# A change to a kernel

A Trainium2 kernel in raw Bass. Each change is traced through the code before it is run; then its result is given, and at the end why.

## The inputs

From the reference program:

~~~python
kernel_name = 'mk_rec_standalone_d1_rec_r8_469b24'
~~~

The reference program's inputs, by name, type and shape:

~~~text
r_dense: float32 [2048, 13]
r_sparse: int32 [2048, 26]
L0_rec_embed_tables: float32 [26, 12500, 32]
L0_rec_att_w_w: float32 [32, 8]
L0_rec_att_w_b: float32 [8]
L0_rec_att_d_w: float32 [8, 1]
L0_rec_att_d_b: float32 [1]
L0_rec_fin_w: float32 [45, 1]
L0_rec_fin_b: float32 [1]
~~~

## The kernel

This version passes the check below. Parts that the changes do not touch are left out, as marked.

~~~python
from contextlib import ExitStack
import concourse.bass as bass
from concourse import mybir
P = 128
G = 4
COL_TILES = 4
PAIRS_C = 4
PAIRS_G = COL_TILES * PAIRS_C
TILE = P // COL_TILES
GROUPS_B = 8
ROWS_G = P // GROUPS_B
PAIRS_B = GROUPS_B * PAIRS_G
RING = 4
HIDDEN = 6
BATCH = 4
ROWS_SP = 32
SP_FIELD = 24
TILES_SP = (1, 2, 2, 1)
PLACED = 2
SP_PLACE = 21
SP_FIRST = 13
LOOK = (3, 9, 15, 19)
CHUNKS = 7
CHUNK_ROWS = 14
PART_ROWS = CHUNKS * CHUNK_ROWS
CHUNK_DT = mybir.dt.float16
PARTS = 2
HALVES = (slice(0, 4), slice(4, 7))
TILE_FIELDS = (1, 2, 4, 5, 6, 8, 9, 10, 11, 13, 14, 16, 18, 20, 22)
TILE_FIELDS_LAST = tuple(range(1, 13))
ONEHOTS = 3
CHUNK_BLOCKS = 4
CHUNK_FIELDS = {0: 1, 1: 6, 2: 11, 3: 17}
SPLIT_FIELD = {2: 4, 3: 8}
DMA_SCRATCH = 8192
DIRECT_LAST = 21
FINALS_HOME_FIELD, LATE_EXP_FIELD, LATE_SUMS_FIELD = 2, 3, 5
FIRST_FIELDS = 13
def layout(n_fields, n_dense):
    at, cols = 0, {}
    for name, width in (("offset", n_fields), ("w", TILE), ("fin", GROUPS_B * TILE), ("d", 2 * TILE), ("bias_a", 1),
                        ("bias_s", 1), ("dense_w", n_dense), ("fin_b", 1), ("ident", P),
                        ("look_chunk", CHUNKS), ("look_row", CHUNK_ROWS)):
        cols[name] = slice(at, at + width)
        at += width
    return cols, at
def attention_fm(nc, dense, sparse, tables, params, look_index, sp_index, chunk_numbers, out):
    f32, i32, f32r = mybir.dt.float32, mybir.dt.int32, mybir.dt.float32r
    ALU, ACT, AX = mybir.AluOpType, mybir.ActivationFunctionType, mybir.AxisListType
    B, F = sparse.shape
    assert P * CHUNKS <= 2 ** 11
    V, D = tables.shape[1:]
    N_DENSE = dense.shape[1]
    T = B // P
    QUADS = T // G
    PAIRS = F * (F - 1) // 2
    GROUPS = -(-PAIRS // PAIRS_G)
    BANKS = -(-GROUPS // GROUPS_B)
    FULL = BANKS - 1
    LAST = PAIRS - (GROUPS - 1) * PAIRS_G
    LAST_C = -(-LAST // COL_TILES)
    EARLY_PAIRS = FULL * PAIRS_B
    END_GROUPS = GROUPS - FULL * GROUPS_B
    WIDTH = (GROUPS - 1) * PAIRS_G + LAST_C * COL_TILES
    COPIES = F - 1
    LOOKS = len(LOOK)
    assert P * PART_ROWS >= V and P * PART_ROWS - V <= V and LOOK[-1] < F - 1 and CHUNK_ROWS * D <= PAIRS_C * P
    TILES_Q = LOOKS * G
    TILES = QUADS * TILES_Q
    assert len(TILE_FIELDS) + 1 == TILES_Q and len(TILE_FIELDS_LAST) == TILES_Q - G and CHUNK_BLOCKS == LOOKS
    def place_of(tile):
        return tile // TILES_Q, tile % TILES_Q // G, tile % G
    def tiles_beside(q, f):
        if f == 0:
            return list(range(G)) if q == 0 else []
        at = G + q * TILES_Q
        fields = TILE_FIELDS + (F,) if q < QUADS - 1 else TILE_FIELDS_LAST
        return [at + k for k, beside in enumerate(fields) if beside == f and at + k < TILES]
# ... lines 79 to 83 left out
    SHARED_LAST = next(f for f in range(F) if f * (f + 1) // 2 >= (GROUPS_B + 1) * PAIRS_G) - 3
# ... lines 85 to 90 left out
    def taken_before(tile):
        return max([t + 1 for t in range(tile) if look_bank[t] == look_bank[tile]], default=0)
    def gathers_of(f):
        if f in LOOK:
            return 0
        return G - PLACED if f == SP_FIELD else G
    PLACED_COLS = slice((G - PLACED) * D, G * D)
# ... lines 98 to 107 left out
    PIECES = len(pieces)
    def pieces_before_field(f):
        return sum(1 for piece in pieces if piece[0] < f)
    def pieces_through_group(g):
        return sum(1 for piece in pieces if piece[1] < (g + 1) * PAIRS_G)
    def groups_of(f):
        first, end = f * (f - 1) // 2 // PAIRS_G, f * (f + 1) // 2 // PAIRS_G
        return list(range(first, GROUPS if f == F - 1 else end)) if f else []
    batch_ends = [gr for gr in range(GROUPS) if gr == GROUPS - 1 or
                  gr % BATCH == BATCH - 1 and gr < FULL * GROUPS_B or
                  gr == GROUPS - 4]
    assert groups_of(F - 1) == [GROUPS - 3, GROUPS - 2, GROUPS - 1] and groups_of(F - 2) == [GROUPS - 4]
    BATCHES = len(batch_ends)
    def batches_through_group(gr):
        return 1 + sum(1 for end in batch_ends if end < gr)
    def place(gr):
        return gr % BATCH * 2 + gr % GROUPS_B // BATCH
    EARLY_FIELD = 1 + next(f for f in range(F) if FULL * GROUPS_B in groups_of(f))
    assert EARLY_FIELD < F - 1
    def pairs_c(gr):
        return PAIRS_C if gr < GROUPS - 1 else LAST_C
    def turned_by_dve(q, f):
        return f == F - 1 or q == QUADS - 1 and f >= DIRECT_LAST
# ... lines 131 to 133 left out
    with ctx:
        def sb(name, shape, dt=f32):
            return ctx.enter_context(nc.sbuf_tensor(name, shape, dt))
        def psum(name, shape):
            return ctx.enter_context(nc.psum_tensor(name, shape, f32))
        def sem(name):
            return ctx.enter_context(nc.semaphore(name))
# ... lines 141 to 148 left out
        sp_rows = sb("sp_rows", [T, P], i32)
        look_parts = sb("look_parts", [P, LOOKS, CHUNKS, PARTS, CHUNK_ROWS * D], f32r)
        index = sb("index", [QUADS * LOOKS * G, P], i32)
        index_chunk = sb("index_chunk", [QUADS * LOOKS * G, P], CHUNK_DT)
# ... lines 153 to 157 left out
        look_i = sb("look_i", [P, LOOKS, T])
        look_mask = sb("look_mask", [P, LOOKS, T, CHUNK_ROWS])
        onehot = sb("onehot", [P, ONEHOTS, CHUNKS, P], f32r)
        look_masked = sb("look_masked", [P, D, CHUNK_ROWS])
        emb_t = sb("emb_t", [P, COPIES, P])
        ring = sb("ring", [P, RING, PAIRS_C, COL_TILES, P])
# ... lines 164 to 166 left out
        score, final = (shared[:, 2 * PAIRS_C * P + i * G * WIDTH:2 * PAIRS_C * P + (i + 1) * G * WIDTH].rearrange(
            "p (g e) -> p g e", g=G) for i in range(2))
        raw_group = {0: 2, 1: 0, 2: 2}
        raw = [ring[:, raw_group[n]:raw_group[n] + 2].rearrange("p r c j b -> p (r c j b)")[:, 0:PART_ROWS * D]
               if n in raw_group else shared[:, 0:PART_ROWS * D] for n in range(LOOKS)]
        raw = [cut.rearrange("p (c x) -> p c x", c=CHUNKS) for cut in raw]
        expd = score[:, :, 0:PAIRS]
        wrap, moved = (score[:].rearrange("p g e -> p (g e)")[:, i * T * F:(i + 1) * T * F].rearrange(
# ... lines 175 to 189 left out
        feats = sb("feats", [P, T, N_DENSE])
        feats_w = score[:].rearrange("p g e -> p (g e)")[:, 2 * T * F:2 * T * F + T * N_DENSE].rearrange("p (t n) -> p t n", n=N_DENSE)
        linear = sb("linear", [P, T])
        linear_b = sb("linear_b", [P, T])
        logit = sb("logit", [P, T])
        decay = sb("decay", [P, T])
        decay1 = sb("decay1", [P, T])
        prob = sb("prob", [P, T])
        turned = [psum(f"turned{i}", [P, PAIRS_C, P]) for i in range(2)]
        first = [psum(f"first{i}", [P, PAIRS_C * P]) for i in range(2)]
        sums_s = psum("sums_s", [P, PAIRS_C * P])
        sums_f = psum("sums_f", [P, PAIRS_C * P])
        back = psum("back", [P, PAIRS_C, P])
        back_end = first[1][:].rearrange("p (c b) -> p c b", b=P)
        assert GROUPS % 2 == 1
        looked_own = psum("looked_own", [P, PAIRS_C * P])
        looked_rows = [bank[:, 0:CHUNK_ROWS * D] for bank in (looked_own[:], back[:].rearrange("p c b -> p (c b)"))]
        chunk_first = first[0][:, 0:G * P]
        chunk_here = [turned[i][:, 2, 0:CHUNKS] for i in range(2)]
        ids_first_in = sem("ids_first_in")
        ids_in = sem("ids_in")
        offsets_in = sem("offsets_in")
        par_in = sem("par_in")
        feats_in = sem("feats_in")
        rows_steps = sem("rows_steps")
        rows_first_ready = sem("rows_first_ready")
        rows_ready = sem("rows_ready")
        sp_ids_in = sem("sp_ids_in")
        sp_steps = sem("sp_steps")
        sp_rows_ready = sem("sp_rows_ready")
        sp_gathered = [sem(f"sp_gathered{i}") for i in range(sum(TILES_SP))]
        placed_gathered = sem("placed_gathered")
        placed = sem("placed")
        gathered = [sem(f"gathered{f}") for f in range(F)]
        transposed = sem("transposed")
        turned_made = sem("turned_made")
        look_table_in = [sem(f"look_table_in{n}") for n in range(len(LOOK))]
        look_table_first_in = sem("look_table_first_in")
        look_high_made = [sem(f"look_high_made{n}") for n in range(len(LOOK))]
        look_low_made = [sem(f"look_low_made{n}") for n in range(len(LOOK))]
        spread_made = sem("spread_made")
        chunk_first_spread = sem("chunk_first_spread")
        index_in = sem("index_in")
        index_steps = sem("index_steps")
        index_chunk_made = sem("index_chunk_made")
        chunk_numbers_home = sem("chunk_numbers_home")
        chunk_of_first_in = sem("chunk_of_first_in")
        chunk_of_in = [sem(f"chunk_of_in{i}") for i in range(CHUNK_BLOCKS)]
        chunk_here_made = sem("chunk_here_made")
        look_id_steps = sem("look_id_steps")
        look_mask_made = sem("look_mask_made")
        onehot_made = sem("onehot_made")
        looked = sem("looked")
        look_masked_done = sem("look_masked_done")
        look_summed = sem("look_summed")
        pieces_done = sem("pieces_done")
        first_done = sem("first_done")
# ... lines 247 to 276 left out
        def scores_in_bank(places):
            return back[:].rearrange("p c (e g j) -> p e g c j", g=G, j=COL_TILES)[:, places]
        def finals_in_bank(places, bank):
            return bank.rearrange("p c (j e g) -> p e g c j", e=GROUPS_B, g=G)[:, places]
        every = slice(0, GROUPS_B)
        end_whole = slice(0, GROUPS_B, 2)
        end_last = slice(place(GROUPS - 1), place(GROUPS - 1) + 1)
        assert END_GROUPS == BATCH + 1
        def pairs_of(tile, gr, n):
            cut = tile[:, :, gr * PAIRS_G:(gr + n) * PAIRS_G]
            return cut.rearrange("p g (e c j) -> p e g c j", c=PAIRS_C, j=COL_TILES)
        def chunk_numbers_of(block, n=1):
            rows = chunk_numbers[block:block + n].rearrange("k x -> (k x)").unsqueeze(0)
            return rows.broadcast_to((P, n * G * P))
        def ends_early_bank(q, gr):
            return q == QUADS - 1 and gr == FULL * GROUPS_B - 1
        block = ctx.enter_context(nc.Block())
        @block.sync
        def _(sp):
            by_tile = sparse.rearrange("(p t) f -> p t f", t=T)
            sp.dma_start(ids[:, 0:G], by_tile[:, 0:G]).then_inc(ids_first_in, 16)
            sp.dma_start(ids[:, G:], by_tile[:, G:]).then_inc(ids_in, 16)
            sp.dma_start(index[:], look_index).then_inc(index_in, 16)
            sp.dma_start(sp_ids[:], sp_index).then_inc(sp_ids_in, 16)
            stacked = tables.rearrange("f v d -> (f v) d")
            def load_table(n):
                rows_n = stacked[LOOK[n] * V:LOOK[n] * V + P * PART_ROWS].rearrange(
                    "(p c i) d -> p c (i d)", p=P, c=CHUNKS)
                if n == 0:
                    sp.dma_start(raw[n][:, HALVES[0]], rows_n[:, HALVES[0]]).then_inc(look_table_first_in, 16)
                    sp.dma_start(raw[n][:, HALVES[1]], rows_n[:, HALVES[1]]).then_inc(look_table_in[n], 16)
                else:
                    sp.dma_start(raw[n], rows_n).then_inc(look_table_in[n], 16)
            load_table(0)
            load_table(1)
            sp.wait_ge(sp_rows_ready, 1)
            tiles = 0
            for q in range(QUADS):
                for i in range(PLACED - TILES_SP[q], PLACED):
                    t = q * G + G - PLACED + i
                    for p in range(0, P, ROWS_SP):
                        if tiles == 0 and p == P // 4:
                            sp.wait_ge(look_low_made[0], len(HALVES))
                            load_table(2)
                        if tiles == 0 and p == P // 2:
                            sp.wait_ge(linear_steps, 3)
                            sp.wait_ge(look_low_made[1], len(HALVES))
                            load_table(3)
                        _, at = nc.values_load_multi_w_load_instructions(
                            sp_rows[t:t + 1, p:p + ROWS_SP], engines=(mybir.EngineType.SP,), min_val=0,
                            max_val=F * V - 1, skip_runtime_bounds_check_because="rows are clamped to their table")
                        for k in range(ROWS_SP):
                            sp.dma_start(emb_placed[p + k:p + k + 1, q, i * D:(i + 1) * D],
                                         stacked[bass.ds(at[k], 1), :]).then_inc(sp_gathered[tiles], 16)
                    tiles += 1
            sp.wait_ge(prob_done, 1)
            sp.dma_start(out.rearrange("(p t) -> p t", t=T), prob[:]).then_inc(stored, 16)
            sp.wait_ge(stored, 16)
        @block.gpsimd
        def _(pool):
            stacked = tables.rearrange("f v d -> (f v) d")
            pool.wait_ge(rows_first_ready, 1)
            for q in range(QUADS):
                for f in range(F):
                    if q == 0 and f == FIRST_FIELDS:
# ... lines 342 to 352 left out
                    for g in range(gathers_of(f)):
                        if q == 0 and f < FIRST_FIELDS:
                            row, at = rows_first[:, g, f:f + 1], f * V * D
                        else:
                            row, at = rows[:, q * G + g, f:f + 1], 0
                        pool.indirect_dma_start(
                            emb[:, f, g * D:(g + 1) * D], None, stacked, bass.IndirectOffsetOnAxis(ap=row, axis=0),
                            element_offset=at,
                        ).then_inc(gathered[f], 16)
        @block.tensor
        def _(pe):
            ident = par[:, cols["ident"]]
            w = par[:, cols["w"]]
            fin = par[:, cols["fin"]].rearrange("p (e r) -> p e r", e=GROUPS_B)
            d_sel = par[:, cols["d"]].rearrange("p (e r) -> p e r", e=2)
            pe.wait_ge(par_in, 16)
            pe.wait_ge(spread_made, 1)
            pe.wait_ge(index_chunk_made, 1)
            for g in range(G):
                row = spread[:, g:g + 1].broadcast_to((QUADS * LOOKS * G, P))
                mm = nc.tensor.matmul(chunk_first[:, g * P:(g + 1) * P], row, index_chunk[:], start=True, stop=True)
            mm.then_inc(chunk_first_spread, 1)
            for q in range(QUADS):
                def look_up(tile):
                    of, n, g = place_of(tile)
                    made = (look_high_made[n], look_low_made[n])
                    pe.wait_ge(onehot_made, tile + 1)
                    if taken_before(tile):
                        pe.wait_ge(look_masked_done, taken_before(tile))
                    if look_bank[tile] and q:
                        pe.wait_ge(score_end_done, q)
                    for k in range(PARTS):
                        for c in range(CHUNKS):
                            if of == 0 and g == 0 and c in (HALVES[0].start, HALVES[1].start):
                                pe.wait_ge(made[k], 1 if c == 0 else 2)
                            mm = nc.tensor.matmul(looked_rows[look_bank[tile]], onehot[:, tile % ONEHOTS, c, :],
                                                  look_parts[:, n, c, k, :], start=c == 0 and k == 0,
                                                  stop=c == CHUNKS - 1 and k == PARTS - 1)
                    mm.then_inc(looked, 1)
                def beside(f):
                    for tile in tiles_beside(q, f):
                        look_up(tile)
                def first_products(gr):
                    pe.wait_ge(pieces_done, q * PIECES + pieces_through_group(gr))
                    if gr >= 2:
                        pe.wait_ge(relu_done, q * GROUPS + (gr - 1))
                    if gr == 1 and q:
                        pe.wait_ge(final_done, q * BANKS)
                    n = pairs_c(gr)
                    for j in range(COL_TILES):
                        mm = nc.tensor.matmul(first[gr % 2][j * TILE:(j + 1) * TILE, 0:n * P], w,
                                              ring[:, gr % RING, 0:n, j, :], start=True, stop=True)
                    mm.then_inc(first_done, 1)
                def final_products(gr):
                    n, e = gr // GROUPS_B, gr % GROUPS_B
                    if e == 0 and n:
                        pe.wait_ge(second_f_done, q * FULL + n)
                    row = fin[:, place(gr), :]
                    for j in range(COL_TILES):
                        mm = nc.tensor.matmul(sums_f[j * TILE:(j + 1) * TILE, 0:pairs_c(gr) * P], row,
                                              ring[:, gr % RING, 0:pairs_c(gr), j, :], start=e == 0,
                                              stop=e == GROUPS_B - 1 or gr >= GROUPS - 2, skip_group_check=True)
                    mm.then_inc(finals_done, 1)
                def score_products(batch):
                    first_gr, end = batch_ends[batch - 1] + 1 if batch else 0, batch_ends[batch]
                    n = first_gr // GROUPS_B
                    pe.wait_ge(relu_done, q * GROUPS + (end + 1))
                    if first_gr % GROUPS_B == 0 and n:
                        pe.wait_ge(second_s_done, q * BANKS + n)
                    for gr in range(first_gr, end + 1):
                        tile, half = place(gr) // 2, place(gr) % 2
                        cut = slice(0, pairs_c(gr) * P)
                        mm = nc.tensor.matmul(sums_s[tile * TILE:(tile + 1) * TILE, cut], d_sel[:, half, :],
                                              hidden[:, gr % HIDDEN, cut], start=half == 0,
                                              stop=half == 1 or gr >= FULL * GROUPS_B, skip_group_check=True)
                    mm.then_inc(scores_done, 1)
                def finals_back(n):
                    if n < FULL:
                        pe.wait_ge(second_f_done, q * FULL + (n + 1))
                        if n:
                            pe.wait_ge(score_done, q * FULL + n)
                        else:
                            pe.wait_ge(look_masked_done, shared_through[q])
                    else:
                        pe.wait_ge(second_f_end_done, q + 1)
                    home = back if n < FULL else back_end
                    for c in range(PAIRS_C):
                        mm = nc.tensor.transpose(home[:, c, :], second_f[:, c * P:(c + 1) * P], ident)
                    mm.then_inc(back_f_done, 1)
                def scores_back(n):
                    pe.wait_ge(second_s_done, q * BANKS + (n + 1))
                    if n < FULL:
                        pe.wait_ge(final_done, q * BANKS + (n + 1))
                    for c in range(PAIRS_C):
                        mm = nc.tensor.transpose(back[:, c, :], second_s[:, c * P:(c + 1) * P], ident)
                    mm.then_inc(back_s_done, 1)
# ... lines 449 to 475 left out
                score_products(BATCHES - 1)
                final_products(GROUPS - 1)
                scores_back(FULL)
                beside(F)
                finals_back(FULL)
        @block.scalar
        def _(act):
            act.dma_start(par[:, cols["offset"]], params[:, cols["offset"]]).then_inc(offsets_in, 16)
            rest = slice(cols["offset"].stop, params.shape[1])
            act.dma_start(par[:, rest], params[:, rest]).then_inc(par_in, 16)
            act.dma_start(feats[:], dense.rearrange("(p t) n -> p t n", t=T)).then_inc(feats_in, 16)
            act.wait_ge(index_chunk_made, 1)
            act.dma_start(chunk_numbers.rearrange("k (r p) -> (k r) p", p=P), index_chunk[:]
                          ).then_inc(chunk_numbers_home, 16)
            def make_high(n, part):
                act.wait_ge(look_table_first_in if n == 0 and part == 0 else look_table_in[n], 16)
                nc.scalar.activation(look_parts[:, n, HALVES[part], 0, :], raw[n][:, HALVES[part]], ACT.Copy
                                     ).then_inc(look_high_made[n], 1)
            make_high(0, 0)
            make_high(0, 1)
            act.wait_ge(chunk_numbers_home, 16)
            act.dma_start(chunk_of[:, 1:].rearrange("p n b -> p (n b)"), chunk_numbers_of(1, LOOKS - 1)
                          ).then_inc(chunk_of_first_in, 16)
            act.wait_ge(par_in, 16)
            make_high(1, 0)
            make_high(1, 1)
            for q in range(QUADS):
                def relu_group(gr):
                    act.wait_ge(first_done, q * GROUPS + (gr + 1))
                    if gr >= HIDDEN:
                        act.wait_ge(scores_done, q * BATCHES + batches_through_group(gr - HIDDEN))
                    cut = slice(0, pairs_c(gr) * P)
                    nc.scalar.activation(hidden[:, gr % HIDDEN, cut], first[gr % 2][:, cut], ACT.Relu,
                                         bias=par[:, cols["bias_a"]]).then_inc(relu_done, 1)
                def copy_finals(n):
                    act.wait_ge(finals_done, q * GROUPS + (n + 1) * GROUPS_B)
                    if n:
                        act.wait_ge(back_f_done, q * BANKS + n)
                    nc.scalar.activation(second_f[:], sums_f[:], ACT.Copy).then_inc(second_f_done, 1)
                def copy_scores(n):
                    act.wait_ge(scores_done, q * BATCHES + batches_through_group(min((n + 1) * GROUPS_B, GROUPS) - 1))
                    if n:
                        act.wait_ge(back_s_done, q * BANKS + n)
                    nc.scalar.activation(second_s[:], sums_s[:], ACT.Identity,
                                         bias=par[:, cols["bias_s"]]).then_inc(second_s_done, 1)
                def exponentiate_late(of):
                    act.wait_ge(max_done, of + 1)
                    for g in range(G):
                        nc.scalar.activation(expd[:, g, EARLY_PAIRS:], score[:, g, EARLY_PAIRS:PAIRS], ACT.Exp,
                                             bias=neg_max[:, g:g + 1],
                                             accum_out=late[:, 0, g:g + 1]).then_inc(late_exp_done, 1)
                        if g == 1:
                            act.wait_ge(rise_done, of + 1)
                            nc.scalar.activation(fade[:], rise[:], ACT.Exp).then_inc(fade_done, 1)
                def finals_home(n, of=q):
                    act.wait_ge(back_f_done, of * BANKS + (n + 1))
                    whole = GROUPS_B if n < FULL else END_GROUPS - 1
                    mv = nc.scalar.activation(pairs_of(final, n * GROUPS_B, whole),
                                              finals_in_bank(every, back[:]) if n < FULL else finals_in_bank(end_whole, back_end), ACT.Copy)
                    if n == FULL:
                        end = final[:, :, (GROUPS - 1) * PAIRS_G:].rearrange("p g (c j) -> p g c j", j=COL_TILES)
                        mv = nc.scalar.activation(end, finals_in_bank(end_last, back_end)[:, 0, :, 0:LAST_C, :], ACT.Copy)
                    mv.then_inc(final_done, 1)
                def scores_home(n):
                    act.wait_ge(back_s_done, q * BANKS + (n + 1))
                    nc.scalar.activation(pairs_of(score, n * GROUPS_B, GROUPS_B), scores_in_bank(every),
                                         ACT.Copy).then_inc(score_done, 1)
                def exponentiate_early():
                    act.wait_ge(early_max_done, q + 1)
                    for g in range(G):
                        nc.scalar.activation(expd[:, g, 0:EARLY_PAIRS], score[:, g, 0:EARLY_PAIRS], ACT.Exp,
                                             bias=neg_max_early[:, g:g + 1],
                                             accum_out=early[:, 0, g:g + 1]).then_inc(early_exp_done, 1)
                def place_rows():
                    act.wait_ge(placed_gathered, (QUADS * PLACED - sum(TILES_SP)) * 16)
                    for i in range(sum(TILES_SP[:q]), sum(TILES_SP[:q + 1])):
                        act.wait_ge(sp_gathered[i], P * 16)
                    nc.scalar.activation(emb[:, SP_FIELD, PLACED_COLS], emb_placed[:, q, :], ACT.Copy
                                         ).then_inc(placed, 1)
                def load_chunks(n):
                    block = (q + 1) * LOOKS + n
                    if block < QUADS * LOOKS:
                        act.wait_ge(onehot_made, (block - LOOKS + 1) * G)
                        act.dma_start(chunk_of[:, n], chunk_numbers_of(block)).then_inc(chunk_of_in[n], 16)
                def copy_turned(f):
                    if (q, f) in copies:
                        act.wait_ge(transposed, q * F + (f + 1))
                        if q or f > 1:
                            act.wait_ge(pieces_done, q * PIECES + pieces_before_field(2 if f == 2 else f - 1))
                        nc.scalar.activation(turned[f % 2][:, 0, :], emb_t[:, f, :], ACT.Copy).then_inc(turned_made, 1)
                copy_turned(1)
                for f in range(1, F):
                    if f == SP_PLACE:
                        place_rows()
                    copy_turned(f + 1)
                    if q and f == FINALS_HOME_FIELD:
                        finals_home(FULL, q - 1)
                    if q and f == LATE_EXP_FIELD:
                        exponentiate_late(q - 1)
                    for n in range(LOOKS):
                        if f == CHUNK_FIELDS[n]:
                            load_chunks(n)
                    if q == 0:
                        for n in range(2, LOOKS):
                            for part in range(len(HALVES)):
                                if f == SPLIT_FIELD[n] - 1:
                                    make_high(n, part)
                    done = groups_of(f)
                    for gr in done:
                        relu_group(gr)
                        if gr == done[-1] and f == EARLY_FIELD:
                            exponentiate_early()
                        if gr % GROUPS_B == GROUPS_B - 1:
                            copy_finals(gr // GROUPS_B)
                        if gr and gr % GROUPS_B == 0 and not ends_early_bank(q, gr - 1):
                            finals_home(gr // GROUPS_B - 1)
                            copy_scores(gr // GROUPS_B - 1)
                            scores_home(gr // GROUPS_B - 1)
                        if ends_early_bank(q, gr):
                            copy_scores(FULL - 1)
                            finals_home(FULL - 1)
                            scores_home(FULL - 1)
                copy_scores(FULL)
                if q < QUADS - 1:
                    act.wait_ge(finals_done, (q + 1) * GROUPS)
                    act.wait_ge(back_f_done, q * BANKS + FULL)
                    nc.scalar.activation(second_f[:], sums_f[:], ACT.Copy).then_inc(second_f_end_done, 1)
                else:
                    finals_home(FULL)
                    exponentiate_late(q)
            act.wait_ge(logit_done, 1)
            nc.scalar.activation(decay[:], logit[:], ACT.Exp, scale=-1.0).then_inc(decay_done, 1)
        @block.vector
        def _(dve):
            dve.wait_ge(ids_first_in, 16)
            nc.vector.tensor_scalar(clamped[:, 0:G, 0:FIRST_FIELDS], ids[:, 0:G, 0:FIRST_FIELDS], float(-V), float(V - 1),
                                    ALU.max, ALU.min).then_inc(rows_steps, 1)
            dve.wait_ge(rows_steps, 1)
            nc.vector.tensor_scalar(wrap[:, 0:G, 0:FIRST_FIELDS], clamped[:, 0:G, 0:FIRST_FIELDS], 0.0, float(V),
# ... lines 615 to 620 left out
            dve.wait_ge(index_in, 16)
            nc.vector.tensor_scalar(index_clamped[:], index[:], float(-V), float(V - 1), ALU.max, ALU.min
                                    ).then_inc(index_steps, 1)
            dve.wait_ge(index_steps, 1)
            nc.vector.tensor_scalar(index_wrap[:], index_clamped[:], 0.0, float(V), ALU.is_lt, ALU.mult
                                    ).then_inc(index_steps, 1)
            dve.wait_ge(index_steps, 2)
            nc.vector.scalar_tensor_tensor(index_part[:], index_clamped[:], -0.5 * (CHUNK_ROWS - 1), index_wrap[:],
                                           ALU.add, ALU.add).then_inc(index_steps, 1)
            dve.wait_ge(index_steps, 3)
            nc.vector.tensor_scalar(index_wrap[:], index_part[:], 1.0 / CHUNK_ROWS, 2.0 ** 23, ALU.mult, ALU.add
                                    ).then_inc(index_steps, 1)
            dve.wait_ge(index_steps, 4)
# ... lines 634 to 636 left out
            dve.wait_ge(sp_ids_in, 16)
            nc.vector.tensor_scalar(sp_clamped[:], sp_ids[:], float(-V), float(V - 1), ALU.max, ALU.min
                                    ).then_inc(sp_steps, 1)
            dve.wait_ge(sp_steps, 1)
            nc.vector.tensor_scalar(sp_wrap[:], sp_clamped[:], 0.0, float(V), ALU.is_lt, ALU.mult).then_inc(sp_steps, 1)
            dve.wait_ge(sp_steps, 2)
            nc.vector.scalar_tensor_tensor(sp_rows[:], sp_clamped[:], float(SP_FIELD * V), sp_wrap[:], ALU.add, ALU.add
                                           ).then_inc(sp_rows_ready, 1)
            def make_onehot(tile, f):
                of, n, g = place_of(tile)
                numbers, here = chunk_of[:, n, g * P:(g + 1) * P], chunk_here[f % 2]
                if of == 0 and n == 0:
                    dve.wait_ge(chunk_first_spread, 1)
                    numbers, here = chunk_first[:, g * P:(g + 1) * P], par[:, cols["look_chunk"]]
                elif of == 0:
                    dve.wait_ge(chunk_of_first_in, 16)
                else:
                    dve.wait_ge(chunk_of_in[n], of * 16)
                if tile >= ONEHOTS:
                    dve.wait_ge(looked, tile - ONEHOTS + 1)
                shape = (P, CHUNKS, P)
                nc.vector.tensor_tensor(onehot[:, tile % ONEHOTS], numbers.unsqueeze(1).broadcast_to(shape),
                                        here.unsqueeze(2).broadcast_to(shape), ALU.is_equal).then_inc(onehot_made, 1)
            def make_low(n, part):
                dve.wait_ge(look_high_made[n], part + 1)
                nc.vector.tensor_tensor(look_parts[:, n, HALVES[part], 1, :], raw[n][:, HALVES[part]],
                                        look_parts[:, n, HALVES[part], 0, :], ALU.subtract).then_inc(look_low_made[n], 1)
            make_onehot(0, 0)
            make_onehot(1, 0)
            make_low(0, 0)
            make_low(0, 1)
            make_onehot(2, 0)
            dve.wait_ge(rows_first_ready, 1)
            dve.wait_ge(ids_in, 16)
            nc.vector.tensor_scalar(clamped[:], ids[:], float(-V), float(V - 1), ALU.max, ALU.min).then_inc(rows_steps, 1)
            dve.wait_ge(rows_steps, 3)
            nc.vector.tensor_scalar(wrap, clamped[:], 0.0, float(V), ALU.is_lt, ALU.mult).then_inc(rows_steps, 1)
            dve.wait_ge(offsets_in, 16)
            offset = par[:, cols["offset"]].unsqueeze(1).broadcast_to((P, T, F))
            nc.vector.tensor_tensor(moved, clamped[:], offset, ALU.add).then_inc(rows_steps, 1)
            dve.wait_ge(rows_steps, 5)
            nc.vector.tensor_tensor(rows[:], moved, wrap, ALU.add).then_inc(rows_ready, 1)
            dve.wait_ge(rows_ready, 1)
            for n, f in enumerate(LOOK):
                made = n * 4
                nc.vector.tensor_tensor(look_id[:, n, :], clamped[:, :, f], wrap[:, :, f], ALU.add
                                        ).then_inc(look_id_steps, 1)
                dve.wait_ge(look_id_steps, made + 1)
                nc.vector.tensor_scalar(look_part[:, n, :], look_id[:, n, :], 1.0 / CHUNK_ROWS,
                                        -0.5 * (CHUNK_ROWS - 1) / CHUNK_ROWS, ALU.mult, ALU.add
                                        ).then_inc(look_id_steps, 1)
                dve.wait_ge(look_id_steps, made + 2)
                nc.vector.tensor_scalar(look_chunk[:, n, :], look_part[:, n, :], 2.0 ** 23, -2.0 ** 23,
                                        ALU.add, ALU.add).then_inc(look_id_steps, 1)
                dve.wait_ge(look_id_steps, made + 3)
                nc.vector.scalar_tensor_tensor(look_i[:, n, :], look_chunk[:, n, :], float(-CHUNK_ROWS),
                                               look_id[:, n, :], ALU.mult, ALU.add).then_inc(look_id_steps, 1)
            dve.wait_ge(look_id_steps, 4 * LOOKS)
            rows_of = par[:, cols["look_row"]].unsqueeze(1).broadcast_to((P, LOOKS * T, CHUNK_ROWS))
            i_of = look_i[:].rearrange("p n t -> p (n t)").unsqueeze(2).broadcast_to((P, LOOKS * T, CHUNK_ROWS))
            nc.vector.tensor_tensor(look_mask[:].rearrange("p n t i -> p (n t) i"), rows_of, i_of, ALU.is_equal
                                    ).then_inc(look_mask_made, 1)
# ... lines 699 to 709 left out
            for q in range(QUADS):
# ... lines 711 to 721 left out
                        tr = nc.vector.transpose(emb_t[:, f, :], emb[:, f, :])
                    tr.then_inc(transposed, 1)
                def take_looked(tile):
                    of, n, g = place_of(tile)
                    dve.wait_ge(looked, tile + 1)
                    if tile:
                        dve.wait_ge(look_summed, tile)
                    mask = look_mask[:, n, of * G + g:of * G + g + 1, :].broadcast_to((P, D, CHUNK_ROWS))
                    nc.vector.tensor_tensor(look_masked[:], looked_rows[look_bank[tile]].rearrange("p (i d) -> p d i", d=D), mask,
                                            ALU.mult).then_inc(look_masked_done, 1)
                    dve.wait_ge(look_masked_done, tile + 1)
                    nc.vector.tensor_reduce(emb[:, LOOK[n], g * D:(g + 1) * D], look_masked[:], AX.X, ALU.add
                                            ).then_inc(look_summed, 1)
                def pair_products(f, a, b):
                    gr, at = a // PAIRS_G, a % PAIRS_G
                    i = a - f * (f - 1) // 2
                    n = b - a
                    if q == 0 and at == 0 and gr in raw_group.values():
                        dve.wait_ge(look_low_made[max(n for n in raw_group if raw_group[n] == gr)], len(HALVES))
                    if at == 0 and gr >= RING:
                        dve.wait_ge(finals_done, q * GROUPS + (gr - RING + 1))
                    slot = ring[:, gr % RING].rearrange("p c j b -> p (c j) b")
                    nc.vector.tensor_tensor(slot[:, at:at + n, :], emb_t[:, i:i + n, :],
                                            turned[f % 2][:, 0, :].unsqueeze(1).broadcast_to((P, n, P)),
                                            ALU.mult).then_inc(pieces_done, 1)
                def late_maximum(of):
                    dve.wait_ge(back_s_done, (of + 1) * BANKS)
                    nc.vector.tensor_copy(pairs_of(score, FULL * GROUPS_B, END_GROUPS - 1),
                                          scores_in_bank(end_whole))
                    end = score[:, :, (GROUPS - 1) * PAIRS_G:].rearrange("p g (c j) -> p g c j", j=COL_TILES)
                    nc.vector.tensor_copy(end, scores_in_bank(end_last)[:, 0, :, 0:LAST_C, :]
                                          ).then_inc(score_end_done, 1)
                    dve.wait_ge(score_end_done, of + 1)
                    nc.vector.tensor_reduce(neg_max_late[:], score[:, :, EARLY_PAIRS:PAIRS], AX.X, ALU.max,
                                            negate=True).then_inc(late_max_done, 1)
                    dve.wait_ge(late_max_done, of + 1)
                    nc.vector.tensor_tensor(neg_max[:], neg_max_early[:], neg_max_late[:], ALU.min).then_inc(max_done, 1)
                    dve.wait_ge(max_done, of + 1)
                    nc.vector.tensor_tensor(rise[:], neg_max[:], neg_max_early[:], ALU.subtract).then_inc(rise_done, 1)
                def late_sums(of):
                    dve.wait_ge(final_done, (of + 1) * BANKS)
# ... lines 763 to 784 left out
                if q == 0:
                    for tile in tiles_beside(q, 0)[:-1]:
                        take_looked(tile)
                        if tile == 0:
                            for part in range(len(HALVES)):
                                make_low(1, part)
                        if tile < 2:
                            make_onehot(3 + tile, 0)
                if q:
                    dve.wait_ge(pieces_done, q * PIECES)
                turn_field(0)
                turn_field(1)
                for f in range(F):
                    if q == 0:
                        for n in range(2, LOOKS):
                            for part in range(len(HALVES)):
                                if f == SPLIT_FIELD[n]:
                                    make_low(n, part)
                    if f and turned_by_dve(q, f):
                        turn_field(f)
# ... lines 805 to 807 left out
                    if 0 < f < F - 1 and not turned_by_dve(q, f + 1):
                        turn_field(f + 1)
                    for tile in tiles_beside(q, f) if f else []:
                        if tile + 1 < TILES:
                            make_onehot(tile + 1, f)
                    for field, a, b in pieces:
                        if field == f:
                            pair_products(f, a, b)
                    before = []
                    if f == 1:
                        before = tiles_beside(q, 0)[-1:] if q == 0 else tiles_beside(q - 1, F)
                    elif f:
                        before = tiles_beside(q, f - 1)
# ... lines 821 to 826 left out
                    if f == EARLY_FIELD:
                        dve.wait_ge(score_done, (q + 1) * FULL)
                        nc.vector.tensor_reduce(neg_max_early[:], score[:, :, 0:EARLY_PAIRS], AX.X, ALU.max,
                                                negate=True).then_inc(early_max_done, 1)
                dve.wait_ge(final_done, q * BANKS + FULL)
# ... lines 832 to 852 left out
def lay_out_params(att_w, att_b, att_d, att_d_b, fin_w, fin_b, n_fields, vocab):
    import numpy as np
    D, H = att_w.shape
# ... lines 856 to 881 left out
def kernel(r_dense, r_sparse, L0_rec_embed_tables, L0_rec_att_w_w, L0_rec_att_w_b, L0_rec_att_d_w,
# ... lines 883 to 901 left out
    args = [nc.dram_tensor(name, a.shape, mybir.dt.from_np(a.dtype), kind="ExternalInput").ap()
            for name, a in arrays.items()]
    chunk_numbers = nc.dram_tensor("chunk_numbers", (arrays["dense"].shape[0] // (P * G) * len(LOOK), G * P),
                                   CHUNK_DT, kind="Internal").ap()
    out = nc.dram_tensor("out", (arrays["dense"].shape[0],), mybir.dt.float32, kind="ExternalOutput").ap()
# ... lines 907 to 909 left out
~~~

## The check

Each version is built for the chip and then run in the instruction-level simulator with its race detector on. The run must end, and the outputs must be finite and agree with the reference within bounds. A version can fail by a data race, a semaphore race, a deadlock, NaN or inf, wrong values, a read of memory that it has not written, or a refusal by the build. The simulator fills memory that was never written with NaN and refuses most reads of bytes that still belong to an earlier tile.

## Change 1, to the kernel above

~~~diff
--- before.py
+++ after.py
@@ -205,6 +205,7 @@
         looked_own = psum("looked_own", [P, PAIRS_C * P])
         looked_rows = [bank[:, 0:CHUNK_ROWS * D] for bank in (looked_own[:], back[:].rearrange("p c b -> p (c b)"))]
         chunk_first = first[0][:, 0:G * P]
+        raw_copy = [bank[:, 0:CHUNK_ROWS * D] for bank in (sums_s, first[1])]
         chunk_here = [turned[i][:, 2, 0:CHUNKS] for i in range(2)]
         ids_first_in = sem("ids_first_in")
         ids_in = sem("ids_in")
@@ -225,6 +226,7 @@
         turned_made = sem("turned_made")
         look_table_in = [sem(f"look_table_in{n}") for n in range(len(LOOK))]
         look_table_first_in = sem("look_table_first_in")
+        look_raw_copied = sem("look_raw_copied")
         look_high_made = [sem(f"look_high_made{n}") for n in range(len(LOOK))]
         look_low_made = [sem(f"look_low_made{n}") for n in range(len(LOOK))]
         spread_made = sem("spread_made")
@@ -316,11 +318,11 @@
                     t = q * G + G - PLACED + i
                     for p in range(0, P, ROWS_SP):
                         if tiles == 0 and p == P // 4:
-                            sp.wait_ge(look_low_made[0], len(HALVES))
+                            sp.wait_ge(look_low_made[0], CHUNKS)
                             load_table(2)
                         if tiles == 0 and p == P // 2:
                             sp.wait_ge(linear_steps, 3)
-                            sp.wait_ge(look_low_made[1], len(HALVES))
+                            sp.wait_ge(look_low_made[1], CHUNKS)
                             load_table(3)
                         _, at = nc.values_load_multi_w_load_instructions(
                             sp_rows[t:t + 1, p:p + ROWS_SP], engines=(mybir.EngineType.SP,), min_val=0,
@@ -375,7 +377,6 @@
             for q in range(QUADS):
                 def look_up(tile):
                     of, n, g = place_of(tile)
-                    made = (look_high_made[n], look_low_made[n])
                     pe.wait_ge(onehot_made, tile + 1)
                     if taken_before(tile):
                         pe.wait_ge(look_masked_done, taken_before(tile))
@@ -383,8 +384,10 @@
                         pe.wait_ge(score_end_done, q)
                     for k in range(PARTS):
                         for c in range(CHUNKS):
-                            if of == 0 and g == 0 and c in (HALVES[0].start, HALVES[1].start):
-                                pe.wait_ge(made[k], 1 if c == 0 else 2)
+                            if of == 0 and g == 0 and k == 0 and c in (HALVES[0].start, HALVES[1].start):
+                                pe.wait_ge(look_high_made[n], 1 if c == 0 else 2)
+                            if of == 0 and g == 0 and k == 1:
+                                pe.wait_ge(look_low_made[n], c + 1)
                             mm = nc.tensor.matmul(looked_rows[look_bank[tile]], onehot[:, tile % ONEHOTS, c, :],
                                                   look_parts[:, n, c, k, :], start=c == 0 and k == 0,
                                                   stop=c == CHUNKS - 1 and k == PARTS - 1)
@@ -491,6 +494,11 @@
                 act.wait_ge(look_table_first_in if n == 0 and part == 0 else look_table_in[n], 16)
                 nc.scalar.activation(look_parts[:, n, HALVES[part], 0, :], raw[n][:, HALVES[part]], ACT.Copy
                                      ).then_inc(look_high_made[n], 1)
+                for c in range(HALVES[part].start, HALVES[part].stop):
+                    copy = n * CHUNKS + c
+                    if copy >= 2:
+                        act.wait_ge(look_low_made[(copy - 2) // CHUNKS], (copy - 2) % CHUNKS + 1)
+                    nc.scalar.activation(raw_copy[copy % 2], raw[n][:, c], ACT.Copy).then_inc(look_raw_copied, 1)
             make_high(0, 0)
             make_high(0, 1)
             act.wait_ge(chunk_numbers_home, 16)
@@ -659,10 +667,11 @@
                                         here.unsqueeze(2).broadcast_to(shape), ALU.is_equal).then_inc(onehot_made, 1)
             def make_low(n, part):
                 dve.wait_ge(look_high_made[n], part + 1)
-                nc.vector.tensor_tensor(look_parts[:, n, HALVES[part], 1, :], raw[n][:, HALVES[part]],
-                                        look_parts[:, n, HALVES[part], 0, :], ALU.subtract).then_inc(look_low_made[n], 1)
-            make_onehot(0, 0)
-            make_onehot(1, 0)
+                for c in range(HALVES[part].start, HALVES[part].stop):
+                    copy = n * CHUNKS + c
+                    dve.wait_ge(look_raw_copied, copy + 1)
+                    nc.vector.tensor_tensor(look_parts[:, n, c, 1, :], raw_copy[copy % 2],
+                                            look_parts[:, n, c, 0, :], ALU.subtract).then_inc(look_low_made[n], 1)
             make_low(0, 0)
             make_low(0, 1)
             make_onehot(2, 0)
@@ -737,7 +746,7 @@
                     i = a - f * (f - 1) // 2
                     n = b - a
                     if q == 0 and at == 0 and gr in raw_group.values():
-                        dve.wait_ge(look_low_made[max(n for n in raw_group if raw_group[n] == gr)], len(HALVES))
+                        dve.wait_ge(look_low_made[max(n for n in raw_group if raw_group[n] == gr)], CHUNKS)
                     if at == 0 and gr >= RING:
                         dve.wait_ge(finals_done, q * GROUPS + (gr - RING + 1))
                     slot = ring[:, gr % RING].rearrange("p c j b -> p (c j) b")
~~~

### Trace

1. The diff, in order.
   - `raw_copy` gives new names to the first 448 columns (`CHUNK_ROWS * D`, which fit a 512-column bank) of PSUM banks `sums_s` and `first[1]`.
   - A new semaphore, `look_raw_copied`.
   - The SP waits on `look_low_made[0]` and `[1]` go from 2 to 7.
   - In `look_up`, the `made` tuple goes, the high waits stay, and low waits become `c + 1`.
   - `make_high` adds per-chunk ACT copies into `raw_copy`.
   - `make_low` becomes one subtract per chunk, and `make_onehot(0, 0)` and `make_onehot(1, 0)` disappear from the lines before it.
   - The `pair_products` wait goes to `CHUNKS`.

2. Operands of the new instructions. The ACT copy reads SBUF `raw[n][:, c]`, [P, 448], and writes fp32 PSUM. The subtract reads one PSUM tensor, `raw_copy`, and one SBUF tensor, `look_parts[:, n, c, 0, :]`, and writes SBUF. The Trainium skill (PSUM page) allows ScalarE 4-byte writes and at most one PSUM tensor input on VectorE. Both forms are legal.

3. Can the two-slot handshake stall? For n = 0, copies 0 and 1 need no wait. Copy 2 waits `look_low_made[0]` >= 1, copy 3 waits 2, and copy 6 waits 5. DVE chunk c waits `look_raw_copied` >= c + 1. Chunk 4 also needs high_made 2, which ACT issues after copy 3; copy 3 needs low 2, already possible. For n = 1, copy 7 waits `look_low_made[0]` >= 6, copy 8 waits 7, and copy 9 waits `look_low_made[1]` >= 1. That last increment comes after `take_looked(0)` on DVE, which needs only table 0 from ACT. `chunk_of_first_in` is issued before that block. The handshake advances.

4. Tables 2 and 3. Table 2 is copied by ACT at f = 3 and subtracted at DVE f = 4; table 3 at f = 7 and f = 8. Copy 23 holds ACT until DVE begins f = 8. ACT has called `copy_turned(8)` before `make_high(3, 0)`, so the printed order gives DVE its turned field.

5. Do the borrowed banks meet their owners? Group 1 is complete with field 8, since 36 >= 32 and field 7 ends at 28. `first_products(1)` waits `pieces_done` through group 1, whose field-8 product follows `make_low(3, ...)` on DVE. `sums_s` is written first by `score_products(0)`, after relu of the groups of batch 0, later still. Consecutive copies alternate banks, and each reuse waits on the subtract of two copies earlier. No collision shows.

6. Raw buffer reuse. SP loads table 2 over table 0 after `look_low_made[0]` reaches 7. The seventh subtract waited for copy 6, ACT's last read of that raw. Table 3 and the ring wait in `pair_products` follow the same count of 7. The low counts in `look_up` match too: chunk c with k = 1 waits c + 1, and 7 increments arrive in all.

7. The removed calls. Which one-hots are still made? Printed calls are `make_onehot(2, 0)`, then `make_onehot(3 + tile, 0)` for tile 0 and 1, giving 3 and 4. After that comes `make_onehot(tile + 1, f)` for tiles beside f >= 1. `tiles_beside` starts those at G = 4, so it gives 5 and up. With TILES = 64 at four quads the guard `tile + 1 < TILES` ends at 63. Nothing printed makes tiles 0 and 1. The diff moves neither call; it deletes both.

8. First trip on PE. `look_up(0)` executes `pe.wait_ge(onehot_made, tile + 1)`, needing 1. The first increment is now that of `make_onehot(2, 0)`, which waits `chunk_first_spread` (PE has supplied it) and, because 2 < ONEHOTS, no `looked`. It writes slot 2 % 3 = 2. The wait is met with slot 2 filled and slot 0 empty.

9. Does something else fill slot 0 in time? `look_up(0)` reads `onehot[:, 0, c, :]`, c from 0 to 6, as the stationary operand. The next writer of slot 0 is `make_onehot(3, 0)`, called after `take_looked(0)`, itself behind `looked` >= 1. So that write is ordered after the read, which is no race: the read simply finds the tensor `onehot` with no writer yet for slot 0. It is its own `sb` allocation, not a view of `shared` or `ring` in the printed lines. The bytes are unwritten on every schedule, hence NaN in the simulator.

10. Second trip. `look_up(1)` needs 2, met by `make_onehot(3, 0)`; it reads slot 1, also unwritten, because tile 4, its first writer, waits `looked` >= 2. `look_up(2)` needs 3, met after tile 4, and reads the right slot 2.

11. The end of the count. There are 62 increments for 64 tiles, so `look_up(62)` asks for 63 and would never be released. An earlier stall at `look_up(3)`, which now needs tile 5's one-hot at f = 1, depends on PE lines 449 to 475 and on DVE lines 805 to 807, both left out. Either stall comes after `look_up(0)` has read slot 0.

12. Weighing. The raw-copy scheme itself holds on the printed lines. The deleted one-hot calls give a certain read of unwritten SBUF by the first lookup matmul, ahead of any hang from the short count. NaN would follow from the same read if it were reported by its value rather than by its source. The forecast is a failure met at the read of `onehot` slot 0, with the deadlock ranked behind it.

Verdict before the run: it reads memory that it has not written, or goes out of bounds (chance of passing: 2 in 100).

### Result

The version read memory that it had not written, or went out of bounds.

~~~text
RuntimeError: Attempt to read data for sbuf tensor onehot (id: 25) accessed memory that's uninitialized
~~~

## Trying a fix

Steps 7 to 9 found this fault: the message's uninitialized sbuf tensor `onehot` is slot 0, read by `look_up(0)`. The deleted `make_onehot(0, 0)` and `make_onehot(1, 0)` must return before `make_low(0, 0)`, which also restores slot 1 and the count of 64.

~~~diff
--- before.py
+++ after.py
@@ -673,4 +673,6 @@
                     nc.vector.tensor_tensor(look_parts[:, n, c, 1, :], raw_copy[copy % 2],
                                             look_parts[:, n, c, 0, :], ALU.subtract).then_inc(look_low_made[n], 1)
+            make_onehot(0, 0)
+            make_onehot(1, 0)
             make_low(0, 0)
             make_low(0, 1)
~~~

Each wait on `onehot_made` again counts the one-hot that the lookup reads, and slots 0 and 1 have writers. The restored calls need only `chunk_first_spread`, which does not depend on the raw copies, so they add no wait cycle. The remaining risk is a fault in the copy scheme that the first read hid, such as a left-out user of `sums_s` or `first[1]`. The printed owners come later, so a pass is likely. Chance of passing: 90 in 100.

The patched version passed the check.

The run confirms that the two restored calls cure the fault, with the interleaved raw copies kept; the patched version was not run on a chip. The patch gives up no part of the change's copy scheme and adds no order beyond the two calls that the kernel had before. The count of 64 in the cause rests partly on left-out lines, since no printed call makes the one-hots of tiles 20, 36 and 52.

## Why change 1 failed

The rule, from the code, is that `onehot_made` counts one-hots and does not identify them. Before the change, DVE made the one-hots in tile order from tile 0, so a count of `tile + 1` also meant that the slot `tile % ONEHOTS` was filled.

A chip would be harmed as well (not run): tiles 0 and 1 would use leftover bytes, and with 62 increments for 64 tiles the wait in `look_up(62)` is never met, if no earlier wait stalls first.

The trace in hindsight. The forecast was right, for the right cause; steps 7 to 9 decided it. Step 7 overreads the code: it lets the printed loop make every one-hot from 5 up, but that loop runs over `range(F)`, while tiles 19, 35 and 51 stand beside field F, so the one-hots of tiles 20, 36 and 52 must come from left-out lines. The count of 62 therefore rests on the kernel that passed having made all 64, and the verdict does not depend on it. Recounted: copy 9 waits for 1 on table 1, copy 23 for 1 on table 3, group 1 ends inside field 8 (28 < 32 <= 36), and 62 increments face a need of 63. Step 11's possible stall at `look_up(3)` rested on left-out lines, as it said; its hang was not run. Step 4 leaned on `turn_field`, partly left out. The passing run of the patched version, which keeps the two borrowed banks, the chunk counts and the interleaved copies as the change wrote them, agrees with steps 2 to 6 in the simulator.

To carry over. When a diff rewrites a function beside a list of start-up calls, list which calls remain and match each counted wait to the slot its increment fills. A count can be met by a later item's producer while the slot being read was never written.
